# A change to a kernel

A Trainium2 kernel in Tile. Each change is traced through the code before it is run; then its result is given, and at the end why.

## The inputs

The reference program's inputs, by name, type and shape:

~~~text
x: float32 [1250, 512]
src: int32 [40000]
dst: int32 [40000]
L0_gnn_W_self: float32 [512, 512]
L0_gnn_W_neigh: float32 [512, 512]
L0_gnn_b: float32 [512]
L0_ffn_Wr_sp: float32 [512, 8]
L0_ffn_br_sp: float32 [8]
L0_ffn_Wr_fq: float32 [512, 8]
L0_ffn_br_fq: float32 [8]
L0_ffn_Ws1: float32 [512, 256]
L0_ffn_bs1: float32 [256]
L0_ffn_Ws2: float32 [256, 512]
L0_ffn_bs2: float32 [512]
L0_ffn_W1_sp: float32 [8, 512, 256]
L0_ffn_b1_sp: float32 [8, 256]
L0_ffn_W2_sp: float32 [8, 256, 512]
L0_ffn_b2_sp: float32 [8, 512]
L0_ffn_W1_fq: float32 [8, 512, 256]
L0_ffn_b1_fq: float32 [8, 256]
L0_ffn_W2_fq: float32 [8, 256, 512]
L0_ffn_b2_fq: float32 [8, 512]
L1_gnn_Wk: float32 [512, 256]
L1_gnn_bk: float32 [256]
L1_gnn_Wq: float32 [512, 256]
L1_gnn_bq: float32 [256]
L1_gnn_Wv: float32 [512, 256]
L1_gnn_bv: float32 [256]
L1_gnn_Wa: float32 [256, 512]
L1_gnn_ba: float32 [512]
L1_gnn_Wf: float32 [512, 512]
L1_gnn_bf: float32 [512]
L1_ffn_W_gate: float32 [512, 8]
L1_ffn_b_gate: float32 [8]
L1_ffn_W_thr: float32 [512, 1]
L1_ffn_b_thr: float32 [1]
L1_ffn_W_exp: float32 [8, 512, 512]
L1_ffn_b_exp: float32 [8, 512]
~~~

## The kernel

This version passes the check below. Parts that the changes do not touch are left out, as marked.

~~~python
from contextlib import ExitStack
import concourse.bass as bass
import concourse.tile as tile
from concourse import mybir
from concourse.bass import ds
from concourse.masks import make_identity
from concourse._compat import with_exitstack
FP = mybir.dt.float32
FR = mybir.dt.float32r
HP = mybir.dt.float16
I32 = mybir.dt.int32
U16 = mybir.dt.uint16
AF = mybir.ActivationFunctionType
OP = mybir.AluOpType
AX = mybir.AxisListType
PE = mybir.EngineType.PE
ACT = mybir.EngineType.Activation
DVE = mybir.EngineType.DVE
N = 1250
D = 512
E = 8
H = 8
DK = 32
NE = 40000
TP = 125
NT = N // TP
KD = D // 128
S = 2 * NT
OV = 2 * E
NB = OV + 16 + 2 * E
SE = E - 2
XB, XS = NT, 5
EPS = 1e-5
BANK = 512
NU = 5
NP = 1256
# ... lines 37 to 48 stand in the diff
    nc = tc.nc
    PS = bass.MemoryType.PSUM
    const = ctx.enter_context(tc.tile_pool(name="const", bufs=1))
    persist = ctx.enter_context(tc.tile_pool(name="persist", bufs=1))
    dram = ctx.enter_context(tc.tile_pool(name="dram", bufs=1, space=bass.MemoryType.DRAM))
    stage = ctx.enter_context(tc.tile_pool(name="stage", bufs=2))
    small = ctx.enter_context(tc.tile_pool(name="small", bufs=3))
    xnp = ctx.enter_context(tc.tile_pool(name="xnp", bufs=2))
    def tok(i):
        return slice(i * TP, (i + 1) * TP)
    def wide(i):
        return slice(i * TP, i * TP + 128)
    def split(hi, lo, src, engine=nc.vector):
        nc.scalar.copy(hi, src)
        return engine.tensor_tensor(lo, src, hi.bitcast(FP), OP.subtract)
    def fill(s, *parts):
        at, shapes = 0, []
        for m in parts:
            k, c = m.shape[0] // 128, m.shape[1]
            nc.sync.dma_start(s[:, at:at + k * c].rearrange("p (k c) -> p k c", k=k),
                              m.rearrange("(k p) c -> p k c", p=128))
            shapes.append((at, k, c))
            at += k * c
        return s, shapes
    def fetch(stage, *parts):
        return fill(stage.tile([128, KD * D], FP, name="ws", tag="ws"), *parts)
    def halves(fetched, which, dst, by_pool=False):
        s, shapes = fetched
        at, k, c = shapes[which]
        split(*dst, s[:, at:at + k * c].rearrange("p (k c) -> p k c", k=k), nc.gpsimd if by_pool else nc.vector)
        return dst
    def mm3(ps, lhs, rhs, start=True, stop=True):
        n = len(lhs)
        for q, ((lh, ll), (rh, rl)) in enumerate(zip(lhs, rhs)):
# ... lines 83 to 86 left out
    ident = const.tile([128, 128], FP, name="ident")
    make_identity(nc, ident)
    eps = const.tile([TP, 1], FP, name="eps")
    nc.gpsimd.memset(eps, EPS)
    identr = const.tile([128, 128], FR, name="identr")
    nc.vector.tensor_copy(identr, ident)
    x = persist.tile([TP, NT, D], FP, name="x")
    kept = const.tile([TP, NT, 2], FP, name="kept")
    big = [persist.tile([128, KD * D], FR, name=f"big{q}") for q in range(4)]
# ... lines 96 to 106 left out
    zeros = const.tile([128, D // 2], FP, name="zeros")
    nc.vector.memset(zeros, 0.0)
    def clear(q):
        b = OV + 4 * q
        nc.sync.dma_start(Ysd[b * 128:(b + 4) * 128, :].rearrange("(p b) (h c) -> p (b h) c", p=128, h=2),
                          zeros[:, None, :].to_broadcast([128, 8, D // 2]))
    CLEARED = [0, 1, 2, 3, 8, 9, 10]
# ... lines 114 to 122 left out
    nc.gpsimd.iota(e_i, pattern=[[1, E]], base=0, channel_multiplier=0)
# ... lines 124 to 130 left out
    def scales(mv, i=None):
        both = small.tile([TP, 2], FP, name="both") if i is None else kept[:, i, :]
        rstd, shift = both[:, 0:1], both[:, 1:2]
# ... lines 134 to 136 left out
    def stats(i, keep=False):
        return scales(sums(i)[0], i if keep else None)
    def normed(i, scales, by_vector=False, pool=None):
        xn = (pool or xnp).tile([TP, D], FP, name="xn")
        if by_vector:
            nc.vector.tensor_scalar(xn, x[:, i, :], scales[0], scales[1], op0=OP.mult, op1=OP.add)
            return xn
        nc.scalar.activation(xn, x[:, i, :], AF.Identity, bias=scales[1], scale=scales[0])
        return xn
    def transposed(hi, lo, src, psum):
        pt = psum.tile([128, KD, TP], FP, name="pt", tag="sm")
# ... lines 148 to 150 left out
    def rows126(pool, n):
        rows = [pool.tile([TP + 1, D], FR, name=f"xr{q}") for q in range(n)]
        for t in rows:
            nc.gpsimd.memset(t[96:].bitcast(FP), 0.0)
        return rows
    def brought(rows, src):
        r = rows[0]
        rows.append(rows.pop(0))
        nc.sync.dma_start(r[:TP].bitcast(FP), src)
        return r
    def features(r, psum):
        pt = psum.tile([128, KD, TP + 1], FR, name="ptr", tag="sm")
        for k in range(KD):
            nc.tensor.transpose(pt[:, k, :], r[:, k * 128:(k + 1) * 128], identr[:TP + 1, :TP + 1])
        return pt[:, :, :TP].bitcast(FP)
    def spread(i, rows, xt, psum):
        xn = normed(i, stats(i))
        if rows is not None:
            r = brought(rows, xn)
        nc.sync.dma_start(xnd[tok(i), :], xn)
        yield
        if rows is None:
            r = psum.tile([128, KD, TP], FP, name="pt", tag="sm")
            for k in range(KD):
                nc.tensor.transpose(r[:, k, :], xn[:, k * 128:(k + 1) * 128], ident[:TP, :TP])
            (nc.scalar.copy if i < NT - 1 else nc.vector.tensor_copy)(xt, r)
        else:
            nc.vector.tensor_copy(xt, features(r, psum))
        yield
        yield from routed(i, xt, psum)
    def routed(i, xt, psum):
        p = sm(psum, "plg")
# ... lines 183 to 185 left out
        q = slice(2 * i, 2 * i + 2)
        w = [TP, 2, E]
        nc.vector.tensor_tensor(lgt[:, q], p[:TP, :2 * E].rearrange("p (s e) -> p s e", s=2), br, OP.add)
        nc.vector.tensor_reduce(gate[:, q], lgt[:, q], AX.X, OP.max)
        nc.vector.tensor_tensor(dif[:, q], lgt[:, q], gate[:, q, None].to_broadcast(w), OP.subtract)
        nc.vector.tensor_scalar(lgt[:, q], dif[:, q], 0.0, -float(E), op0=OP.is_equal, op1=OP.mult)
        nc.vector.tensor_tensor(lgt[:, q], lgt[:, q], e_i[:, None, :].to_broadcast(w), OP.add)
        nc.vector.tensor_reduce(gate[:, q], lgt[:, q], AX.X, OP.min)
        nc.vector.tensor_tensor(O[:, i].rearrange("p (s e) -> p s e", s=2), lgt[:, q],
                                gate[:, q, None].to_broadcast(w), OP.is_equal)
        yield
    turned_last = []
    def turned(xg, xs, psum):
        pts = [psum.tile([128, KD, 128], FR, name="ptx", tag="sm") for b in range(2)]
        for b, pt in enumerate(pts):
            for k in range(KD):
                nc.tensor.transpose(pt[:, k, :], xg[:, b, k * 128:(k + 1) * 128], identr)
        for b, pt in enumerate(pts):
            r = split(*(t[:, :, b * 128:(b + 1) * 128] for t in xs), pt.bitcast(FP))
        turned_last[:] = [r.ins]
# ... lines 206 to 245 stand in the diff
    nc.sync.dma_start(b_gnn0, a["L0_gnn_b"][None, :].to_broadcast([TP, D]))
    nc.sync.dma_start(xnd[N:, :].rearrange("p (h c) -> p h c", h=2), zeros[:NU * 256 - N, None, :].to_broadcast([NU * 256 - N, 2, D // 2]))
    CTd = dram.tile([NT, TP, N], U16, name="CTd")
# ... lines 249 to 301 stand in the diff
                nc.gpsimd.memset(t[:, :, TP:].bitcast(FP), 0.0)
            transposed(h[:, :, :TP], l[:, :, :TP], xn, pss)
            return [(h[:, k, :], l[:, k, :]) for k in range(KD)]
        ws, ahead = [whole(0), whole(2)], {}
        def matrix(q):
            for k in range(KD):
# ... lines 308 to 315 stand in the diff
                for z, (l, r) in enumerate(((0, 0), (0, 1), (1, 0))):
                    nc.tensor.matmul(p, ahead[i][k][l], w[r][:, k, :], start=k + z == 0, stop=k + z == KD + 1)
                    if k + z < KD + 1:
                        yield
            if q == 0:
                split(XWh[:, i, :], XWl[:, i, :], p[:TP])
# ... lines 322 to 346 stand in the diff
            nc.sync.dma_start(xg.bitcast(FP), xnd[u * 256:(u + 1) * 256, :].rearrange("(b p) c -> p b c", p=128))
            return xg
        def unit_ready(u, units):
            if u == 0:
                return turned(units[0], small_pair(3, KD), pss)
            return turned(units[1], [t.rearrange("p b (h c) -> p (b h) c", h=2) for t in units[:2]], pss)
        def router_constants():
            room = fetched[0][0][:TP, 2 * BANK:]
            cols_i = room[:, :128].bitcast(I32)
            nc.gpsimd.iota(cols_i, pattern=[[1, 128]], base=0, channel_multiplier=0)
            cols = room[:, 128:256]
            nc.vector.tensor_copy(cols, cols_i)
            ones, below = (room[:, 256 + 64 * q:256 + 64 * (q + 1)].bitcast(HP)[:, :TP] for q in range(2))
            nc.gpsimd.memset(ones, 1.0)
            nc.gpsimd.affine_select(below, ones, pattern=[[1, TP]], compare_op=OP.is_gt, fill=0.0,
                                    base=0, channel_multiplier=-1)
            tri = room[:, 384:640].rearrange("p (e f) -> p e f", e=2 * E)
            nc.gpsimd.memset(tri, 1.0)
            nc.gpsimd.affine_select(tri, tri, pattern=[[1, 2 * E], [-1, 2 * E]], compare_op=OP.is_ge, fill=0.0,
                                    base=0, channel_multiplier=0)
            node_i = room[:, 640:640 + S].bitcast(I32)
            nc.gpsimd.iota(node_i, pattern=[[TP, NT], [0, 2]], base=0, channel_multiplier=1)
            node = room[:, 680:680 + S // 2].bitcast(HP)
            nc.vector.tensor_copy(node, node_i)
            return cols_i, cols, ones, below, tri, node
        def prefetched():
# ... lines 373 to 380 stand in the diff
            nc.vector.reciprocal(rdeg, rdeg)
            nc.gpsimd.tensor_tensor(x[:, j, :], x[:, j, :], b_gnn0, OP.add)
# ... lines 383 to 427 stand in the diff
                        ct = ctp.tile([TP, N], U16, name="ct")
                        degs = small.tile([TP, 3], FP, name="degs")
                        nc.vector.memset(degs, 0.0)
                        for b, i0 in enumerate(range(0, NT, 4)):
                            ni = min(4, NT - i0)
                            pt = psct.tile([128, 4, 126], FR, name="ptc")
                            for i in range(ni):
                                nc.tensor.transpose(pt[:, i, :], C[:, i0 + i, wide(j)], identr[:126, :126])
                            nc.scalar.activation(
                                ct[:, i0 * TP:(i0 + ni) * TP].rearrange("p (i q) -> p i q", q=TP),
                                pt[:TP, :ni, :TP].bitcast(FP), AF.Copy, accum_out=degs[:, b:b + 1])
                        nc.sync.dma_start(CTd[j], ct)
                        deg = small.tile([TP, 1], FP, name="deg")
                        nc.vector.tensor_reduce(deg, degs, AX.X, OP.add)
                        pa = sm(pss, "pa")
                        for i in range(NT):
                            for q, xw in enumerate((XWh, XWl)):
                                nc.tensor.matmul(pa, C[:TP, i, wide(j)], xw[:, i, :],
                                                 start=(i + q == 0), stop=(i + q == NT))
                            if i in (3, 7) and j > 1:
                                next(parts[j - 2])
                            if i in (1, 5) and j == NT - 1:
                                early_xs.append(unit_ready(len(early_xs), units))
                            if i == NT - 1 and j == NT - 1:
                                next(parts[j - 1])
                        parts.append(finish(j, pa[:TP], deg, rows if j < NT - 2 else None))
                        if j < NT - 1:
                            next(parts[j])
                        if j == NT - 3:
                            units, early_xs = [unit_rows(u) for u in range(3)], []
                        if j == NT - 2:
                            units.append(unit_rows(3))
        with cond.Else():
# ... lines 461 to 489 stand in the diff
                                             start=(c == 0), stop=(c == EC - 1))
                    flat = pc.rearrange("p b c -> p (b c)")[:, :N]
                    ct = cp.tile([TP, N], U16, name="sct")
                    nc.vector.tensor_copy(ct, flat)
                    nc.sync.dma_start(CTd[j], ct)
                    deg = small.tile([TP, 1], FP, name="sdeg")
                    nc.vector.tensor_reduce(deg, ct, AX.X, OP.add)
                    pa = sm(pss, "spa")
                    for i in range(NT):
                        pt = sm(pss, "sptc")
                        both = xnp.tile([TP, D], FP, name="both", tag="xn")
                        cf, ci_ = both[:, :TP], both[:, 128:128 + TP]
                        nc.vector.tensor_copy(cf, ct[:, tok(i)])
                        nc.tensor.transpose(pt[:TP, :TP], cf, ident[:TP, :TP])
                        nc.vector.tensor_copy(ci_, pt[:TP, :TP])
# ... lines 505 to 519 stand in the diff
        n = sum(r.shape[0] for r in rows)
        s = xnp.tile([n, D], FP, name="stk", tag="xn")
        at = 0
        for r in rows:
            nc.sync.dma_start(s[at:at + r.shape[0]], r)
            at += r.shape[0]
        t = pool.tile([96, D], FR, name=name)
        nc.vector.memset(t.bitcast(FP), 0.0)
        for q in (0, 64):
            nc.scalar.copy(t[q:q + n], s)
        nc.vector.tensor_tensor(t[32:32 + n], s, t[:n].bitcast(FP), OP.subtract)
        return t
    def stacked_gates(pool, G, n, psum, name):
        t = pool.tile([96, NP], FR, name=name)
        nc.gpsimd.memset(t.bitcast(FP), 0.0)
        for i0 in range(0, NT, 4):
            ni = min(4, NT - i0)
            pt = psum.tile([128, BANK], FP, name="ptg", tag="sm")
            for i in range(ni):
                nc.tensor.transpose(pt[:n, tok(i)], G[:, i0 + i, :], ident[:TP, :TP])
            src, c = pt[:n, :ni * TP], slice(i0 * TP, (i0 + ni) * TP)
            for q in range(2):
                nc.scalar.copy(t[32 * q:32 * q + n, c], src)
            nc.vector.tensor_tensor(t[64:64 + n, c], src, t[:n, c].bitcast(FP), OP.subtract)
# ... lines 544 to 546 left out
    bp = bctx.enter_context(tc.tile_pool(name="bp", bufs=1))
    pss = psctx.enter_context(tc.tile_pool(name="bps", bufs=8, space=PS))
    with ExitStack() as ph:
        stage2 = ph.enter_context(tc.tile_pool(name="bstage", bufs=2))
        stages = [stage2, stage2, stage, stage]
        ep = ph.enter_context(tc.tile_pool(name="ep", bufs=2))
        b1 = bp.tile([128, 2 * E + 1, 2], FP, name="b1")
        nc.sync.dma_start(b1.rearrange("p e m -> p (e m)"), a["b1_cols"])
        list_i = bp.tile([128, NB], I32, name="list_i")
        regs2 = bp.tile([1, 9], I32, name="regs2")
        hsh, hsl = (bp.tile([128, 2, NU * 256], FR, name=n) for n in ("hsh", "hsl"))
        def rows_of(cols):
            xg = room_for_rows()
            for q in range(2):
                nc.gpsimd.indirect_dma_start(xg[:, q, :].bitcast(FP), None, xnd[:, :],
                                             bass.IndirectOffsetOnAxis(ap=cols[:, q:q + 1], axis=0))
            return xg
        def new_turned(xg):
            return turned(xg, [ep.tile([128, KD, 256], FR, name=f"xs{q}", tag=f"xs{q}") for q in range(2)], pss)
        def pair(pool):
            return [pool.tile([128, 2, D], FR, name=n, tag=n) for n in ("wh1", "wl1")]
        def first_product(xs, w1, bias, h=None, lo=nc.vector, ms=range(2)):
# ... lines 569 to 579 left out
        def second_product(h, w2, dst, in_two=False):
# ... lines 581 to 605 left out
        fp = fr.enter_context(tc.tile_pool(name="fp", bufs=1))
# ... lines 607 to 623 left out
        with tc.high_priority():
# ... lines 625 to 653 left out
            first = fp.tile([TP, 2, S], FP, name="first")
# ... lines 655 to 702 left out
        def of_any(ex, st):
            bias = ep.tile([128, 2], FP, name="bias", tag="bias")
# ... lines 705 to 708 left out
        why = dict(min_val=0, skip_runtime_bounds_check_because="clamped above")
# ... lines 710 to 727 left out
        def first(z):
# ... lines 729 to 733 left out
        with tc.For_i(1, n_ov, 1) as k:
            ex = nc.values_load(regs2[0:1, ds(k + 1, 1)], engines=SPe, max_val=2 * E - 1, **why)
            f, bias = of_any(ex, stage)
# ... lines 737 to 777 left out
    THIRDS = [(0, 500, 4), (500, 500, 4), (1000, 250, 2)]
# ... lines 779 to 785 left out
    def queries(t, pr):
        c0, n, _ = THIRDS[t]
# ... lines 788 to 795 left out
    with ExitStack() as fr:
        f2 = fr.enter_context(tc.tile_pool(name="df2", bufs=3, side="right"))
        fp = fr.enter_context(tc.tile_pool(name="dfp", bufs=1, side="right"))
# ... lines 799 to 806 left out
        ready, parts, last = {}, {}, []
# ... lines 808 to 821 left out
        def normal(i):
            with tc.issue_after(last[0]):
                rstd, shift = scales(parts[i])
# ... lines 825 to 829 left out
        def queries_keys(t, q, m):
            c0, n, _ = THIRDS[t]
            w = COLS[t]
            c = slice(c0, c0 + n)
            dst = (Qd, Kd)[q]
# ... lines 835 to 838 left out
            hi, lo = (f2.tile([128, 500], FR, name=nm)[:, :n] for nm in ("qh", "ql"))
# ... lines 840 to 888 left out
    gc = gctx.enter_context(tc.tile_pool(name="gc", bufs=1, side="right"))
    e1 = octx.enter_context(tc.tile_pool(name="de1", bufs=1, side="right"))
    e2 = octx.enter_context(tc.tile_pool(name="de2", bufs=2, side="right"))
    psc = lctx.enter_context(tc.tile_pool(name="dpsc", bufs=3, space=PS))
    pso = lctx.enter_context(tc.tile_pool(name="dpso", bufs=2, space=PS))
    def counts(t, j):
        c0, n, _ = THIRDS[t]
# ... lines 896 to 898 left out
    steps = [(t, pr, j) for t in range(3) for pr in range(H // 2) for j in range(NT)]
# ... lines 900 to 902 left out
    def part(w, f, k):
        src = f[0][:, k * D:(k + 1) * D]
# ... lines 905 to 911 left out
    def score(s):
        t, pr, j = steps[s]
        c0, n, _ = THIRDS[t]
# ... lines 915 to 968 left out
    def out_a(t, f, bank):
# ... lines 970 to 980 left out
        hi, lo = (o[:, f, :n] for o in o1[t])
# ... lines 982 to 999 left out
    def prepared_gates():
# ... lines 1001 to 1013 left out
        ints = gc.tile([TP, 128], I32, name="gints")
        nc.gpsimd.iota(ints, pattern=[[1, 128]], base=0, channel_multiplier=0)
        g["cols"] = gc.tile([TP, 128], FP, name="gcols")
        nc.vector.tensor_copy(g["cols"], ints)
# ... lines 1018 to 1022 left out
        nc.gpsimd.iota(nint, pattern=[[TP, NT]], base=0, channel_multiplier=1)
        g["node"] = gc.tile([TP, NT], HP, name="gnode")
        nc.vector.tensor_copy(g["node"], nint)
        g["ones"], g["below"] = (gc.tile([TP, TP], HP, name=f"g{n}") for n in ("ones", "below"))
        nc.gpsimd.memset(g["ones"], 1.0)
        nc.gpsimd.affine_select(g["below"], g["ones"], pattern=[[1, TP]], compare_op=OP.is_gt, fill=0.0,
                                base=0, channel_multiplier=-1)
        g["tri"] = gc.tile([1, SE, SE], FP, name="gtri")
        nc.gpsimd.memset(g["tri"], 1.0)
        nc.gpsimd.affine_select(g["tri"], g["tri"], pattern=[[1, SE], [-1, SE]], compare_op=OP.is_ge, fill=0.0,
                                base=0, channel_multiplier=0)
# ... lines 1034 to 1037 left out
    later = []
    for s, (t, pr, j) in enumerate(steps):
# ... lines 1040 to 1058 left out
        if j == NT - 1:
# ... lines 1060 to 1065 left out
            if pr == 3 and t < 2:
                later = [[]] * t + [[(out_a, f) for f in range(KD)]] + [[(out_f, u), (out_f, u + 1)] for u in (0, 2) if t == 0]
# ... lines 1068 to 1073 left out
    with ExitStack() as ph:
        lp = ph.enter_context(tc.tile_pool(name="lp", bufs=1))
        xctx = ExitStack()
        fx = xctx.enter_context(tc.tile_pool(name="fx", bufs=4, side="right"))
        pss = ph.enter_context(tc.tile_pool(name="lps", bufs=8, space=PS))
# ... lines 1079 to 1085 left out
        def weights(f, dst, by_pool=False):
            hi, lo = dst
            for k in range(KD):
                src = f[0][:, k * D:(k + 1) * D]
# ... lines 1090 to 1095 left out
        def turn(i):
            xn = normed(i, (kept[:, i, 0:1], kept[:, i, 1:2]), i % 2, fx)
            nc.sync.dma_start(xn2d[tok(i), :], xn)
            transposed(xTh[:, :, tok(i)], xTl[:, :, tok(i)], xn, pss)
        def logits(t):
# ... lines 1101 to 1107 left out
            def rest():
# ... lines 1109 to 1114 left out
        def gating(i0, i1):
# ... lines 1116 to 1118 left out
            mx, den = (lp.tile([TP, NT], FP, name=nm)[:, :n] for nm in (f"gmx{i0}", f"gden{i0}"))
# ... lines 1120 to 1173 left out
        for add in adds:
# ... lines 1175 to 1177 left out
        qp = ph.enter_context(tc.tile_pool(name="gq", bufs=1))
        q2 = ph.enter_context(tc.tile_pool(name="gq2", bufs=2))
        shape = [TP, NT, SE]
        pr = pss.tile([TP, NT + 1, SE], FP, name="gprk", tag="sm")
        nc.tensor.matmul(pr, gs["below"], O, start=True, stop=False)
        for i in range(NT):
            nc.tensor.matmul(pr[:, i + 1:], gs["ones"], O[:, i:i + 1, :].to_broadcast([TP, NT - i, SE]),
                             start=False, stop=(i == NT - 1))
# ... lines 1186 to 1200 left out
        nc.vector.tensor_tensor(B, B, gs["node"][:, :, None, None].to_broadcast([TP, NT, SE, XB]), OP.mult)
# ... lines 1202 to 1213 left out
        first = qp.tile([TP, SE], FP, name="gfirst")
        nc.vector.tensor_scalar(first, gs["cols"][:, :SE], XB * 128.0, None, op0=OP.mult)
# ... lines 1216 to 1223 left out
        nc.vector.tensor_tensor(tm, gs["tri"], more[:, None, :].to_broadcast([1, SE, SE]), OP.mult)
# ... lines 1225 to 1235 left out
        nc.vector.tensor_tensor(un, gs["cols"][0:1, :MAXB], un, OP.subtract)
        nc.vector.scalar_tensor_tensor(un, ex, float(XB), un, op0=OP.mult, op1=OP.add)
# ... lines 1238 to 1245 left out
        def turned(xg):
            pt = pss.tile([128, KD, 128], FR, name="gptx", tag="sm")
# ... lines 1248 to 1281 left out
        nxt, _ = turned(got.pop(0))
        dense(0, w, 5)()
        why = dict(min_val=0, skip_runtime_bounds_check_because="clamped above")
# ... lines 1285 to 1293 left out
        for at, (e, b) in enumerate(units):
# ... lines 1295 to 1299 left out
            with tc.issue_after(r.ins):
                while len(back) > 4 or back and not waiting:
                    combine(*back.pop(0))
            for _ in range(2):
                if waiting:
                    back.append(fetched_back(*waiting.pop(0)))
            if b == 1:
                w_after = weights(w_next[e + 2], whole((e + 1) % 2 * 2))
                if e + 3 < E:
                    w_next.append(fetch(stage, a["L1_ffn_W_exp"][e + 3]))
# ... lines 1310 to 1314 left out
            if b == XS - 1:
                w_cur = w_after
                for i in range(2 * e, min(NT, 2 * e + 2)):
                    p = sm(pss, "pb")
# ... lines 1319 to 1322 left out
        for i in range(NT):
# ... lines 1324 to 1327 left out
                combine(*fetched_back(*waiting.pop(0)))
            dense(E - 1, w_cur, i)()
            nc.sync.dma_start(out[tok(i), :], x[:, i, :])
    gctx.close()
_OUT = (N, D)
def kernel(**inputs):
    import numpy as _np
    import concourse.bacc as _bacc
    import concourse.tile as _tile
    from concourse import mybir as _mybir
    from concourse.bass_utils import run_bass_kernel_spmd as _run
    v = {n: _np.asarray(x) for n, x in inputs.items()}
    def cols(b):
        return b.reshape(b.shape[0], -1, 128).transpose(2, 0, 1)
    v["W_selfT"] = v.pop("L0_gnn_W_self").T
    v["W_neighT"] = v.pop("L0_gnn_W_neigh").T
    b1 = cols(_np.concatenate([v.pop("L0_ffn_bs1")[None], v.pop("L0_ffn_b1_sp"), v.pop("L0_ffn_b1_fq")]))
    v["b1_rows"] = b1.transpose(1, 0, 2)
    v["b1_cols"] = b1.reshape(128, -1)
    for q in (1, 2):
# ... lines 1348 to 1353 stand in the diff
        x = _np.ascontiguousarray(x)
        arrays[f"in_{name}_dram"] = x
        args[name] = nc.dram_tensor(f"in_{name}_dram", x.shape, _mybir.dt.from_np(x.dtype),
                                    kind="ExternalInput").ap()
    out = nc.dram_tensor("out_0_dram", _OUT, _mybir.dt.float32, kind="ExternalOutput").ap()
    with _tile.TileContext(nc) as tc:
        kernel_body(tc, args, out)
    r = _run(nc, [arrays], core_ids=[0])
    return r.results[0]["out_0_dram"]
~~~

## The check

Each version is built for the chip and then run in the instruction-level simulator with its race detector on. The run must end, and the outputs must be finite and agree with the reference within bounds. A version can fail by a data race, a semaphore race, a deadlock, NaN or inf, wrong values, a read of memory that it has not written, or a refusal by the build. The simulator fills memory that was never written with NaN and refuses most reads of bytes that still belong to an earlier tile. Tile gives a tile its slot at its first write; tiles of one tag take their slots in the order in which the code first writes them, while other ready work may be reordered; a deadlock over slots is found when the kernel is built. The race detector takes semaphore waits and drains, with what follows from them, as order. Queue order serves between TensorE's matmuls and transposes, except in the row-tile case below; on another engine it does not order a compute instruction's write after an earlier compute instruction's read, whatever the distance. It also counts as data races, when nothing orders them, two engines on one PSUM bank and 32-partition quadrant, reads included; two matmuls from different row tiles of one tiling mode into one bank and quadrant; and two Pool instructions in which different Q7 cores both read or both write the same 16 partitions, the cores being counted from each operand's start partition. A wait on an engine's compute instruction covers its earlier compute instructions. Most reads of SBUF or PSUM bytes last written under another tensor's name are refused, padding included.

## Change 1, to the kernel above

~~~diff
--- before.py
+++ after.py
@@ -37,12 +37,35 @@
 GC = 5
 GE = GC * TP
 NG = NE // GE
+SEG = 3
 EC = NE // TP
-CW = 12
-W = 50
-NC = N + W
 SAME = 4096 // GE - 1
-NSTEP = KD + NT * (6 * KD + 1)
+G0 = 3
+NSTEP = NT * (6 * KD + 1)
+def windows():
+    res = []
+    for g in range(NG):
+        chunks, reach = [], 0
+        for c in range(GC):
+            a = SEG if g >= NG // 2 and c >= SEG else 0
+            u = (g * GE + a * TP) / NE
+            k, k1 = (c - a) * TP, (c - a + 1) * TP - 1
+            def rise(edges):
+                return 2 * N * (u + 0.01 * (1 - u)) * edges / NE + N * (edges / NE) ** 2
+            lo = max(0, int(2 * N * u * max(0.0, k - 4 * k ** 0.5) / NE) - 1)
+            w = int(rise(k1 + 4 * k1 ** 0.5)) + 3 - lo
+            at = a and int(rise(a * TP + 5 * (a * TP) ** 0.5)) + 2
+            chunks.append((a, lo, w))
+            reach = max(reach, at + lo + w)
+        res.append((min(max(26, reach + reach % 2), BANK // NT & ~1), chunks))
+    return res
+PLAN = windows()
+for _g in range(0, NG, 4):
+    PLAN[_g:_g + 4] = [(max(w for w, _ in PLAN[_g:_g + 4]), cs) for _, cs in PLAN[_g:_g + 4]]
+CW = max(w for _, cs in PLAN for _, _, w in cs)
+WM = max(w for w, _ in PLAN)
+LATEST = [min(w - max([lo + n for a, lo, n in cs if a] or [0]) for w, cs in PLAN[g & ~3:(g & ~3) + 4]) for g in range(NG)]
+NC = N + WM
 MAGIC = 1.5 * 2.0 ** 23
 @with_exitstack
 def kernel_body(ctx: ExitStack, tc: tile.TileContext, a: dict, out: bass.AP):
@@ -206,40 +229,53 @@
         return xs
     def sm(psum, name):
         return psum.tile([128, BANK], FP, name=name, tag="sm")
-    regs = const.tile([1, NG * GC + 1], I32, name="regs")
+    regs = const.tile([1, 2 * NG + 1], I32, name="regs")
     gctx = ExitStack()
     gp = gctx.enter_context(tc.tile_pool(name="gp", bufs=1))
     rot = gctx.enter_context(tc.tile_pool(name="rot", bufs=2))
     C = gp.tile([126, NT, NC], FR, name="C")
-    cj = gp.tile([TP, TP, GC], HP, name="cj")
+    cj = gp.tile([TP, NT * CW, GC], HP, name="cj")
+    identh = gp.tile([NG, NG], HP, name="identh")
+    nc.gpsimd.tensor_copy(identh, ident[:NG, :NG])
     cells = gp.tile([TP, 2, NG, GC], HP, name="cells")
     b_gnn0 = gp.tile([TP, D], FP, name="b_gnn0")
     xwp = gctx.enter_context(tc.tile_pool(name="xwp", bufs=1))
     XWh = xwp.tile([TP, NT, D], FR, name="XWh")
     XWl = xwp.tile([TP, NT, D], FR, name="XWl")
+    def quarters(m):
+        return [m[k * 128:(k + 1) * 128, :] for k in range(KD)]
     pre_ctx = ExitStack()
     pre = pre_ctx.enter_context(tc.tile_pool(name="pre", bufs=1))
     ids_i = pre.tile([NG, 2, GE], I32, name="ids_i")
+    plan = pre.tile([NG, 2 * GC + 1], FP, name="plan")
     nc.sync.dma_start(ids_i[:, 1, :], a["dst"].rearrange("(g e) -> g e", e=GE))
-    nc.scalar.dma_start(ids_i[:, 0, :], a["src"].rearrange("(g e) -> g e", e=GE))
+    nc.sync.dma_start(ids_i[:, 0, :], a["src"].rearrange("(g e) -> g e", e=GE))
+    nc.sync.dma_start(plan, a["plan"])
     nc.sync.dma_start(x[:, 0, :], a["x"][tok(0), :])
-    fetched = [fetch(stage, a[n]) for n in ("W_neighT", "W_selfT")]
-    for i in range(1, NT):
+    fetched = [fetch(stage, *quarters(a["W_neighT"]))]
+    nc.sync.dma_start(x[:, 1, :], a["x"][tok(1), :])
+    fetched.append(fetch(stage, *quarters(a["W_selfT"])))
+    for i in range(2, NT):
         nc.sync.dma_start(x[:, i, :], a["x"][tok(i), :])
     shift = pre.tile([NG, 1], FP, name="shift")
     nc.gpsimd.memset(shift, -0.496)
     root = pre.tile([TP, 1], FP, name="root")
     nc.scalar.sqrt(root, eps)
-    ci = pre.tile([TP, TP], I32, name="ci")
-    nc.gpsimd.iota(ci, pattern=[[1, TP]], base=0, channel_multiplier=0)
-    nc.vector.memset(C[:, 0, :].bitcast(FP), 0.0)
+    ci = rot.tile([TP, D], I32, name="ci", tag="xh")[:, :NT * CW]
+    nc.gpsimd.iota(ci, pattern=[[1, NT * CW]], base=0, channel_multiplier=0)
     nc.gpsimd.memset(C[:, 5:, :].bitcast(FP), 0.0)
+    def cleared(i, engine):
+        engine(C[:, i, :], zeros[:126, 0:1].to_broadcast([126, NC]))
+    cleared(0, nc.vector.tensor_copy)
+    cleared(1, nc.vector.tensor_copy)
+    cleared(4, nc.vector.tensor_copy)
+    hi = pre.tile([NG, GE], FP, name="hi")
     with tc.high_priority():
-        hi = pre.tile([NG, GE], FP, name="hi")
-        nc.scalar.activation(hi, ids_i[:, 0, :], AF.Identity, bias=shift, scale=1.0 / TP)
-    for i in range(1, 5):
-        nc.scalar.copy(C[:, i, :], zeros[:126, 0:1].to_broadcast([126, NC]))
-    nc.scalar.copy(cj, ci[:, :, None].to_broadcast([TP, TP, GC]))
+        hi_made = nc.scalar.activation(hi, ids_i[:, 0, :], AF.Identity, bias=shift, scale=1.0 / TP)
+    with tc.issue_after(hi_made.ins):
+        cleared(2, nc.scalar.copy)
+        cleared(3, nc.scalar.copy)
+        nc.scalar.copy(cj, ci[:, :, None].to_broadcast([TP, NT * CW, GC]))
     for s, n in enumerate(("sp", "fq")):
         nc.sync.dma_start(wr[:, :, s, :], a[f"L0_ffn_Wr_{n}"].rearrange("(k p) e -> p k e", p=128))
         nc.sync.dma_start(br[:, s, :], a[f"L0_ffn_br_{n}"][None, :].to_broadcast([TP, E]))
@@ -249,53 +285,70 @@
     with gctx as ph:
         pss = ph.enter_context(tc.tile_pool(name="pss", bufs=4, space=PS))
         dst4 = ids_i[:, 1, :].rearrange("g (c e) -> g c e", e=TP)
-        lo, dl = (pre.tile([NG, GE], FP, name=n) for n in ("lo", "dl"))
+        dl = pre.tile([NG, GE], FP, name="dl")
         dl4 = dl.rearrange("g (c e) -> g c e", e=TP)
-        fl = pre.tile([NG, GC + 3], FP, name="fl")
-        first, offs, top, bad1 = fl[:, 0:1], fl[:, 1:GC + 1], fl[:, GC + 1:GC + 2], fl[:, GC + 2:]
-        mx = pre.tile([NG, GC], FP, name="mx")
-        ext = pre.tile([NG, 4], FP, name="ext")
+        lo, cell = (pre.tile([NG, GE], HP, name=n) for n in ("lo", "cell"))
+        fl = pre.tile([NG, 4], FP, name="fl")
+        first, at, top, raw = (fl[:, q:q + 1] for q in range(4))
+        seg = pre.tile([NG, 1], FP, name="seg")
+        begin = pre.tile([NG, GC], FP, name="begin")
         nc.vector.tensor_copy(first, dst4[:, 0, 0:1])
-        nc.vector.tensor_tensor(dl4, dst4, dst4[:, :, 0:1].to_broadcast([NG, GC, TP]), OP.subtract)
-        nc.vector.tensor_scalar(offs, dst4[:, :, 0], first, None, op0=OP.subtract)
-        nc.vector.tensor_reduce(mx, dl4, AX.X, OP.max)
-        nc.vector.tensor_reduce(ext[:, 1:2], dl, AX.X, OP.min)
-        nc.vector.tensor_reduce(ext[:, 0:1], mx, AX.X, OP.max)
-        nc.vector.tensor_reduce(ext[:, 2:3], offs, AX.X, OP.max)
-        nc.vector.tensor_reduce(ext[:, 3:4], offs, AX.X, OP.min)
-        nc.vector.tensor_tensor(mx, mx, offs, OP.add)
-        nc.vector.tensor_scalar(ext[:, 0:1], ext[:, 0:1], CW - 0.5, None, op0=OP.is_gt)
-        nc.vector.tensor_scalar(ext[:, 1:2], ext[:, 1:2], -0.5, None, op0=OP.is_lt)
-        nc.vector.tensor_scalar(ext[:, 2:3], ext[:, 2:3], W - CW + 0.5, None, op0=OP.is_gt)
-        nc.vector.tensor_scalar(ext[:, 3:4], ext[:, 3:4], -0.5, None, op0=OP.is_lt)
-        nc.vector.tensor_reduce(top, mx, AX.X, OP.max)
-        nc.vector.tensor_reduce(bad1, ext, AX.X, OP.max)
-        nc.vector.tensor_tensor(top, top, first, OP.add)
-        pf = pss.tile([1, GC + 2, NG], FP, name="pf", tag="sm")
-        for q, c in enumerate([0] + list(range(2, GC + 3))):
-            nc.tensor.transpose(pf[:, q, :], fl[:, c:c + 1], ident[:NG, :NG])
+        nc.vector.tensor_copy(seg, dst4[:, SEG, 0:1])
+        half = slice(NG // 2, NG)
+        nc.vector.tensor_scalar(begin, plan[:, :GC], first, None, op0=OP.add)
+        nc.vector.tensor_scalar(begin[half, SEG:], plan[half, SEG:GC], seg[half], None, op0=OP.add)
+        nc.vector.tensor_tensor(dl4, dst4, begin[:, :, None].to_broadcast([NG, GC, TP]), OP.subtract)
+        nc.vector.tensor_tensor(raw, seg, first, OP.subtract)
+        nc.vector.tensor_scalar(at, raw, 0.0, plan[:, 2 * GC:], op0=OP.max, op1=OP.min)
+        pf = pss.tile([1, 3, NG], FP, name="pf", tag="sm")
+        for q in range(2):
+            nc.tensor.transpose(pf[:, q, :], fl[:, q:q + 1], ident[:NG, :NG])
         nc.vector.tensor_scalar(hi, hi, MAGIC, MAGIC, op0=OP.add, op1=OP.subtract)
         nc.vector.scalar_tensor_tensor(lo, hi, -float(TP), ids_i[:, 0, :], op0=OP.mult, op1=OP.add)
-        nc.vector.scalar_tensor_tensor(dl, hi, float(CW), dl, op0=OP.mult, op1=OP.add)
-        frow = pre.tile([1, GC + 2, NG], FP, name="frow")
-        nc.scalar.copy(frow, pf)
-        nc.vector.tensor_copy(regs[:, :NG], pf[:, 0, :])
-        nc.vector.tensor_copy(regs[:, NG:NG * GC].rearrange("p (g c) -> p c g", c=GC - 1), pf[:, 1:GC, :])
-        for q, t in enumerate((lo, dl)):
-            pj = pss.tile([TP, GC, NG], FP, name="pj", tag="sm")
+        cell_made = nc.vector.scalar_tensor_tensor(cell, hi, float(CW), dl, op0=OP.mult, op1=OP.add)
+        nc.vector.tensor_copy(regs[:, :2 * NG].rearrange("p (q g) -> p q g", q=2), pf[:, :2, :])
+        for q, t in enumerate((lo, cell)):
+            pj = pss.tile([TP, GC, NG], HP, name="pj", tag="sm")
             for c in range(GC):
-                nc.tensor.transpose(pj[:, c, :], t[:, c * TP:(c + 1) * TP], ident[:NG, :NG])
-            nc.scalar.copy(cells[:, 1 - q].rearrange("p g c -> p c g"), pj)
-        bad = pre.tile([1, 3, NG], FP, name="bad")
-        nc.gpsimd.memset(bad, 0.0)
-        nc.vector.tensor_copy(bad[:, 0, :], frow[:, GC + 1, :])
-        nc.vector.tensor_tensor(bad[:, 1, :NG - 1], frow[:, GC, :NG - 1], frow[:, 0, 1:], OP.is_gt)
-        nc.vector.tensor_tensor(bad[:, 2, :NG - SAME], frow[:, 0, :NG - SAME], frow[:, 0, SAME:], OP.is_ge)
-        flag = pre.tile([1, 1], FP, name="flag")
-        nc.vector.tensor_reduce(flag, bad.rearrange("p a b -> p (a b)"), AX.X, OP.max)
-        nc.vector.tensor_copy(regs[:, NG * GC:], flag)
+                nc.tensor.transpose(pj[:, c, :], t[:, c * TP:(c + 1) * TP], identh)
+            (nc.scalar.copy, nc.vector.tensor_copy)[q](cells[:, 1 - q].rearrange("p g c -> p c g"), pj)
+        def checked():
+            mx, mn = (pre.tile([NG, GC], FP, name=n) for n in ("mx", "mn"))
+            ext = pre.tile([NG, 4], FP, name="ext")
+            out_ = pre.tile([NG, GC], FP, name="out_")
+            with tc.issue_after(cell_made.ins):
+                nc.vector.tensor_reduce(mx, dl4, AX.X, OP.max)
+                nc.vector.tensor_reduce(mn, dl4, AX.X, OP.min)
+            yield
+            yield
+            nc.vector.tensor_tensor(out_, mx, plan[:, GC:2 * GC], OP.is_gt)
+            nc.vector.tensor_reduce(ext[:, 0:1], out_, AX.X, OP.max)
+            nc.vector.tensor_scalar(mn, mn, -0.5, None, op0=OP.is_lt)
+            nc.vector.tensor_reduce(ext[:, 1:2], mn, AX.X, OP.max)
+            nc.vector.memset(ext[:, 2:], 0.0)
+            nc.vector.tensor_tensor(ext[half, 2:3], raw[half], at[half], OP.not_equal)
+            nc.vector.tensor_tensor(mx, mx, begin, OP.add)
+            nc.vector.tensor_reduce(top, mx, AX.X, OP.max)
+            nc.vector.tensor_reduce(raw, ext, AX.X, OP.max)
+            pt = pss.tile([1, 2, NG], FP, name="pt_", tag="sm")
+            for q in range(2):
+                nc.tensor.transpose(pt[:, q, :], fl[:, 2 + q:3 + q], ident[:NG, :NG])
+            rest = pre.tile([1, 2, NG], FP, name="rest")
+            begun_ = pre.tile([1, NG], FP, name="begun_")
+            nc.vector.tensor_copy(rest, pt)
+            with tc.issue_after(cell_made.ins):
+                nc.vector.tensor_copy(begun_, regs[:, :NG])
+            bad = pre.tile([1, 3, NG], FP, name="bad")
+            nc.vector.memset(bad, 0.0)
+            nc.vector.tensor_copy(bad[:, 0, :], rest[:, 1, :])
+            nc.vector.tensor_tensor(bad[:, 1, :NG - 1], rest[:, 0, :NG - 1], begun_[:, 1:], OP.is_gt)
+            nc.vector.tensor_tensor(bad[:, 2, :NG - SAME], begun_[:, :NG - SAME], begun_[:, SAME:], OP.is_ge)
+            flag = pre.tile([1, 1], FP, name="flag")
+            nc.vector.tensor_reduce(flag, bad.rearrange("p a b -> p (a b)"), AX.X, OP.max)
+            nc.vector.tensor_copy(regs[:, 2 * NG:], flag)
+            yield
         def prepared(i):
-            xn = normed(i, stats(i))
+            xn = normed(i, stats(i), by_vector=i < 2)
             h = rot.tile([128, KD, 128], FR, name="xh")
             l = rot.tile([128, KD, 128], FR, name="xl")
             for t in (h, l):
@@ -308,8 +361,8 @@
                 part = fetched[q][0][:, k * D:(k + 1) * D]
                 hi, lo = (t[:, k, :] for t in ws[q])
                 nc.scalar.copy(hi, part)
-                nc.gpsimd.tensor_tensor(lo, part, hi.bitcast(FP), OP.subtract)
-                yield
+                r = nc.gpsimd.tensor_tensor(lo, part, hi.bitcast(FP), OP.subtract)
+            return r.ins
         def by_matrix(i, q):
             p, w = sm(pss, f"p{q}"), ws[q]
             for k in range(KD):
@@ -322,25 +375,22 @@
             else:
                 nc.scalar.copy(x[:, i, :], p[:TP])
             yield
-        def begun():
-            ahead[0] = prepared(0)
-            yield from matrix(0)
         def steps():
+            ahead[1] = prepared(1)
             yield from by_matrix(0, 0)
-            ahead[1] = prepared(1)
-            yield
-            yield from matrix(1)
+            yield from by_matrix(1, 0)
             yield from by_matrix(0, 1)
             for i in range(1, NT):
-                yield from by_matrix(i, 0)
+                if i > 1:
+                    yield from by_matrix(i, 0)
                 if i + 1 < NT:
                     ahead[i + 1] = prepared(i + 1)
-                    yield
                 yield from by_matrix(i, 1)
-        for _ in begun():
-            pass
-        pre_ctx.close()
-        rows = rows126(xwp, 2)
+        with tc.issue_after(cell_made.ins), tc.issue_after(hi_made.ins):
+            ahead[0] = prepared(0)
+        with tc.issue_after(hi_made.ins):
+            matrix(0)
+            with_w = matrix(1)
         xts = [fetched[0][0][:, q * BANK:q * BANK + KD * TP].rearrange("p (k c) -> p k c", k=KD) for q in range(2)]
         def unit_rows(u):
             xg = room_for_rows()
@@ -373,8 +423,8 @@
             f_sh = fetched[1][0], [(0, KD, 256), (KD * 256, 2, D)]
             fill(fetched[1][0], a["L0_ffn_Ws1"], a["L0_ffn_Ws2"])
             return f_sh, halves(f_sh, 0, small_pair(2, KD), by_pool=True)
-        def finish(j, pa, deg, rows=rows):
-            xo = rot.tile([TP, D], FP, name="xo")
+        def finish(j, pa, deg, rows):
+            xo = rot.tile([TP, D], FP, name="xo", tag="xh")
             nc.sync.dma_start(xo, a["x"][tok(j), :])
             rdeg = small.tile([TP, 1], FP, name="rdeg")
             nc.vector.tensor_scalar(rdeg, deg, 1.0, None, op0=OP.max)
@@ -383,45 +433,52 @@
             nc.vector.scalar_tensor_tensor(x[:, j, :], pa, rdeg, x[:, j, :], op0=OP.mult, op1=OP.add)
             nc.vector.scalar_tensor_tensor(x[:, j, :], x[:, j, :], 0.0, xo, op0=OP.max, op1=OP.add)
             return spread(j, rows, xts[j % 2], pss)
-        bad_v = nc.values_load(regs[0:1, NG * GC:], min_val=0, max_val=1,
+        with tc.tile_pool(name="oh", bufs=4) as oh, tc.tile_pool(name="ohj", bufs=3) as ohj, \
+                tc.tile_pool(name="psc", bufs=4, space=PS) as psc:
+            work, checks = steps(), checked()
+            why = dict(min_val=0, skip_runtime_bounds_check_because="all of these are in range")
+            def load_regs(at, engines, most):
+                _, v = nc.values_load_multi_w_load_instructions(regs[0:1, at:at + 4], engines=engines, max_val=most, **why)
+                return list(v)
+            for g in range(NG):
+                w, chunks = PLAN[g]
+                n = max(c[2] for c in chunks)
+                if g % 8 == 7 and g // 8 < 7:
+                    clear(CLEARED[g // 8])
+                if g % 4 == 0:
+                    base = load_regs(g, [PE, ACT], N - 1)
+                    if g >= NG // 2:
+                        later = load_regs(NG + g, [PE], LATEST[g])
+                shape = [TP, NT, n, GC]
+                J = ohj.tile([TP, NT * CW * GC], HP, name="J")[:, :NT * n * GC].rearrange("p (i d c) -> p i d c", d=n, c=GC)
+                nc.vector.tensor_tensor(
+                    J, cj.rearrange("p (i d) c -> p i d c", d=CW)[:, :, :n, :],
+                    cells[:, 0, g, None, None, :].to_broadcast(shape), OP.is_equal)
+                L = oh.tile([TP, TP, GC], HP, name="L")
+                nc.vector.tensor_tensor(
+                    L, cj[:, :TP], cells[:, 1, g, None, :].to_broadcast([TP, TP, GC]), OP.is_equal)
+                win = C[:TP, :, ds(base[g % 4], w)]
+                pc = psc.tile([TP, BANK], FP, name="pc")[:, :NT * w].rearrange("p (i d) -> p i d", d=w)
+                nc.tensor.matmul(pc, identr[:TP, :TP], win, start=True, stop=False)
+                for c, (a_, o, m) in enumerate(chunks):
+                    dst = pc[:, :, o:o + m] if not a_ else pc[:, :, ds(later[g % 4] + o, m)]
+                    nc.tensor.matmul(dst, L[:, :, c], J[:, :, :m, c], start=False, stop=c == GC - 1)
+                nc.scalar.copy(win, pc)
+                if g > 3:
+                    next(checks, None)
+                for _ in range(max(0, (g + 1 - G0) * NSTEP // (NG - G0)) - max(0, (g - G0) * NSTEP // (NG - G0))):
+                    next(work, None)
+            for _ in work:
+                pass
+        f_sh, ws1 = prefetched()
+        with tc.issue_after(with_w):
+            cols_i, cols, ones, below, tri, node = router_constants()
+        pre_ctx.close()
+        rows = rows126(ph.enter_context(tc.tile_pool(name="rp", bufs=1)), 2)
+        bad_v = nc.values_load(regs[0:1, 2 * NG:], min_val=0, max_val=1,
                                skip_runtime_bounds_check_because="an indicator")
         with tc.If(bad_v == 0) as cond:
             with ExitStack() as arm:
-                with tc.tile_pool(name="oh", bufs=4) as oh, \
-                        tc.tile_pool(name="psc", bufs=4, space=PS) as psc:
-                    work = steps()
-                    why = dict(min_val=0, skip_runtime_bounds_check_because="checked before the branch")
-                    def load_regs(at, n, engines, most):
-                        _, v = nc.values_load_multi_w_load_instructions(
-                            regs[0:1, at:at + n], engines=engines, max_val=most, **why)
-                        return list(v)
-                    for g in range(NG):
-                        if g % 8 == 7 and g // 8 < 7:
-                            clear(CLEARED[g // 8])
-                        if g % 4 == 0:
-                            base = load_regs(g, 4, [PE, ACT], N - 1)
-                            offs = load_regs(NG + g * (GC - 1), 4 * (GC - 1), [PE], W - CW)
-                        J = oh.tile([TP, NT, CW, GC], HP, name="J")
-                        shape = [TP, NT, CW, GC]
-                        nc.vector.tensor_tensor(
-                            J, cj[:, :NT * CW].rearrange("p (i d) c -> p i d c", d=CW),
-                            cells[:, 0, g, None, None, :].to_broadcast(shape), OP.is_equal)
-                        L = oh.tile([TP, TP, GC], HP, name="L")
-                        nc.vector.tensor_tensor(
-                            L, cj, cells[:, 1, g, None, :].to_broadcast([TP, TP, GC]), OP.is_equal)
-                        win = C[:TP, :, ds(base[g % 4], W)]
-                        pc = psc.tile([TP, NT, W], FP, name="pc")
-                        nc.tensor.matmul(pc, identr[:TP, :TP], win, start=True, stop=False)
-                        for c in range(GC):
-                            dst = pc[:, :, :CW] if c == 0 else pc[:, :, ds(offs[g % 4 * (GC - 1) + c - 1], CW)]
-                            nc.tensor.matmul(dst, L[:, :, c], J[:, :, :, c], start=False, stop=c == GC - 1)
-                        nc.scalar.copy(win, pc)
-                        for _ in range((g + 1) * NSTEP // NG - g * NSTEP // NG):
-                            next(work, None)
-                    for _ in work:
-                        pass
-                f_sh, ws1 = prefetched()
-                cols_i, cols, ones, below, tri, node = router_constants()
                 with tc.tile_pool(name="ctp", bufs=2) as ctp, tc.tile_pool(name="psct", bufs=4, space=PS) as psct:
                     parts = []
                     for j in range(NT):
@@ -461,29 +518,23 @@
             with ExitStack() as arm:
                 cp = arm.enter_context(tc.tile_pool(name="scp", bufs=1))
                 psc = arm.enter_context(tc.tile_pool(name="spsc", bufs=1, space=PS))
-                for _ in steps():
-                    pass
-                flats = [cp.tile([TP, N + 6], HP, name=f"flat{q}") for q in range(3)]
-                cols = flats[2]
-                ids = fetched[1][0][:TP, :2 * EC].rearrange("p (q c) -> p q c", q=2)
-                ints = fetched[0][0][:TP].bitcast(I32)
-                ids2 = ints[:, :2 * EC].rearrange("p (q c) -> p q c", q=2)
+                flats = [cp.tile([TP, N], HP, name=f"flat{q}") for q in range(3)]
+                col = flats[2]
+                ids = cp.tile([TP, 2, EC], FP, name="ids")
+                ints = cp.tile([TP, 2, EC], I32, name="ints")
                 for q, n in enumerate(("src", "dst")):
-                    nc.sync.dma_start(ids2[:, q, :], a[n].rearrange("(p c) -> p c", p=TP))
-                nc.vector.tensor_copy(ids, ids2)
-                cols_i = ints[:, 2 * EC:2 * EC + N + 6]
-                nc.gpsimd.iota(cols_i, pattern=[[1, N + 6]], base=0, channel_multiplier=0)
-                nc.vector.tensor_copy(cols[:, :N + 6], cols_i)
+                    nc.sync.dma_start(ints[:, q, :], a[n].rearrange("(p c) -> p c", p=TP))
+                nc.vector.tensor_copy(ids, ints)
+                for i in range(NT):
+                    nc.vector.tensor_scalar(col[:, tok(i)], cols[:TP, :TP], float(i * TP), None, op0=OP.add)
                 oh = arm.enter_context(tc.tile_pool(name="soh", bufs=2))
-                for q in CLEARED:
-                    clear(q)
                 for j in range(NT):
                     pc = psc.tile([TP, 3, BANK], FP, name="spc")
                     for c in range(EC):
                         od = oh.tile([TP, TP], HP, name="od")
-                        nc.vector.tensor_scalar(od, cols[:, tok(j)], ids[:, 1, c:c + 1], None, op0=OP.is_equal)
+                        nc.vector.tensor_scalar(od, col[:, tok(j)], ids[:, 1, c:c + 1], None, op0=OP.is_equal)
                         os_ = flats[c % 2][:, :N]
-                        nc.vector.tensor_scalar(os_, cols[:, :N], ids[:, 0, c:c + 1], None, op0=OP.is_equal)
+                        nc.vector.tensor_scalar(os_, col, ids[:, 0, c:c + 1], None, op0=OP.is_equal)
                         for b in range(3):
                             w = min(BANK, N - b * BANK)
                             nc.tensor.matmul(pc[:, b, :w], od, os_[:, b * BANK:b * BANK + w],
@@ -505,15 +556,13 @@
                         for q, xw in enumerate((XWh, XWl)):
                             nc.tensor.matmul(pa[:TP], ci_, xw[:, i, :].bitcast(FP),
                                              start=(i + q == 0), stop=(i + q == NT))
-                    parts = finish(j, pa[:TP], deg)
+                    parts = finish(j, pa[:TP], deg, rows)
                     if j < NT - 1:
                         next(parts)
                         next(parts)
                     if j < NT - 2:
                         next(parts)
                 nxg[0] = 0
-                f_sh, ws1 = prefetched()
-                cols_i, cols, ones, below, tri, node = router_constants()
                 units = [unit_rows(u) for u in range(4)]
                 early_xs = [unit_ready(u, units) for u in range(2)]
     def stacked_rows(pool, rows, name):
@@ -1348,6 +1397,8 @@
         v[f"W{q}_all"] = _np.concatenate([v.pop(f"L0_ffn_W{q}_{s}") for s in ("sp", "fq")])
     for n in ("bq", "bk", "ba"):
         v[f"{n}_cols"] = cols(v.pop(f"L1_gnn_{n}")[None])[:, 0]
+    v["plan"] = _np.array([[c[1] for c in cs] + [c[2] - 0.5 for c in cs] + [LATEST[g]]
+                           for g, (_, cs) in enumerate(PLAN)], _np.float32)
     nc = _bacc.Bacc("TRN2", target_bir_lowering=False, num_devices=1)
     arrays, args = {}, {}
     for name, x in v.items():
~~~

### Trace

1. The hunks in order.
   - Constants: `windows()`, `PLAN`, `CW`, `WM`, `LATEST`, `NC`, `NSTEP`.
   - Setup: `regs` shrinks to 129 words, `cj` becomes [TP, NT*CW, GC], and `identh` and `plan` are new. Weights come in quarters, `ci` moves under tag `xh`, and `C` is cleared by several engines.
   - Index hunk: fp16 `lo`/`cell`, columns `first/at/top/raw`, and the generator `checked()`.
   - Steps: `begun` is gone and `matrix` is no longer a generator.
   - `finish`: `xo` takes tag `xh`, and `rows` moves to pool `rp`.
   - The counting loop, `prefetched()` and `router_constants()` leave the `If`.
   - `Else` gets its own `ids`, `ints` and `col`.
   - Host: `v["plan"]`.

2. Plan numbers. NG = 64.
   - g=0, c=4: `rise(724)` is 0.86, so lo=0 and w=3.
   - g=31, c=4: lo=11, w=14, reach 25, so the window is 26.
   - g=63, c=2: lo=10, `rise(451)` = 27.9, w=20. For c=4, a=3: lo=3, w=19, at=31, reach 53, capped at 50.
   - So CW=20, WM=50 and NC=1300. The cap keeps NT*w at 500 of the 512 fp32 in a bank.
   - `LATEST` near the end is about 50-22=28. The column `later + o + m` stays at or below w, because `LATEST` is the minimum over the four groups that share a window. Base at most 1249 plus 50 stays inside NC.

3. Is `cj[:, :TP]` long enough? NT*CW = 200, which is at least 125. `ci` takes 200 of 512 words. `J` is 10*n*5 elements from a tile of 1000, and its view uses d=n while `cj` uses d=CW. The compared value is i*20+d against `hi*CW+dl`, so the cell labels match. The matmul then reads `J[:, :, :m, c]` into [TP, 10, m], with equal shapes on both sides.

4. fp16 exactness: `lo` is 0..124. `cell` is below 200 when good and below 2048 in size otherwise. `dl` stays fp32 for the checks. Each `pj` transpose writes fp16 in a run of 64, starting at a multiple of 128 bytes. By the Trainium skill's PSUM page, a 2-byte transpose places every element correctly when runs are even in length and word-aligned. `identh` is a Pool copy of `ident`, SBUF to SBUF, which is legal. Input, identity and output are all fp16.

5. Chunk starts. `begin` is written whole, then rows 32..63 from column 3 are rewritten with `seg`. Both inputs start at partition 32. `at` is clamped to 0..LATEST. `ext[half, 2:3]` flags `raw != at`, so a clamped value reaches `bad`. Columns 2 and 3 of `ext` are memset before the reduce. `plan` has 5+5+1 = 11 columns, as does its tile.

6. Registers. `regs[:, :128]` is written from `pf[:, :2, :]`, exactly the two planes transposed; the third plane is never read. The last `load_regs` reads NG+60..NG+63. Flag word 128 is written by `checked()` before `values_load`. Does the generator end? It has three yields and is advanced at g=4, 5, 6 and later; g=6 runs through the flag copy. `raw` is overwritten only after `at` and the comparison have used it.

7. Data that break the plan now run the loop before the branch. A stray `cell` matches no label or a wrong one, so `C` is wrong, but every address is clamped or is a node id. `Else` rebuilds counts from `a[n]` and never reads `C`. Its `XWh`, `XWl` and `x` come from `work`, drained before the branch on both paths. The seven `clear` calls fire at g=7..55.

8. Slots of tag `xh`, two of them. First writes go `ci`, `xh0`, `xh1`, `xh2`, and so on. `xh1` waits for the `cj` copy on ScalarE, which depends only on the iota and follows `hi_made`. `xh2` needs `xh0` released: `by_matrix(0,1)` precedes it. `xh3` needs `xh1`: `by_matrix(1,1)` precedes it. `xo` comes after all of them. No cycle appears. Every `issue_after` points to an instruction already traced whose inputs do not rest on the block.

9. Step count: `by_matrix` yields 11+1, so 24 per node tile against 25 budgeted. PSUM: `pss` 4 and `psc` 4 make 8 banks; `Else` has 4+3. `pt_` in tag `sm` falls between products, with one open product at most beside it.

10. Reused memory. `router_constants` writes `fetched[0]` from column 1024, after the Pool subtractions of `matrix(0)` and `matrix(1)`. `xts` stays below column 1024, so `finish` does not overwrite `cols`. `Else` formerly overwrote both stages; its new `ids` and `ints` are its own tiles. `cols[:TP, :TP]` holds 0..124, and adding i*125 gives at most 1249, exact in fp16. `prefetched()` writes `big` halves after the last product of `work`, an access Tile orders.

11. Is `C` fully written before the first window? Planes 0, 1, 4 by VectorE, 2, 3 by ScalarE, 5..9 by Pool memset: all ten, over 126 rows and NC columns. The rows from `rows126` have 96..125 memset, then DMA writes 0..124, so row 125 is finite.

12. SBUF bytes while `pre`, `oh` and `ohj` are open together.
    - `x` 20480, `big` 32768, `ident`+`identr` 1024, `zeros` 1024, `stage` 16384, `xnp` 4096.
    - `C` 52000, `XWh`+`XWl` 40960, `b_gnn0` 2048, `cj` 2000, `cells` 1280, `rot` 8192. Subtotal 182256.
    - `identh` 128. `pre`: 5024+2528*2+1280*2 plus about 1900 of small tiles, about 14500. `oh` is 4*1250 and `ohj` 3*2000, about 11200 padded. Sum about 208100.
    - `regs`, `wr`, `br`, the router tiles and the `small` pool add perhaps 3800, about 211900 of about 212,800. Some of these declarations are left out, so the exact total cannot be formed. The printed lines do not exceed the limit.

13. Would the moved loop race? Each window is read by TensorE and written by ScalarE through a register offset on `C`, one tensor that Tile tracks. `pc` sits alone in its bank, and the copy follows the last matmul. First start, then accumulation into the same bank, with `start=False` after it, keeps one group per bank.

14. Weighing. No certain fault emerges. The chief remaining risk is the build running out of SBUF in step 12; next comes a planning error, which the flag in step 5 would route to `Else`. The riskiest new access is `pc[:, :, ds(later[g % 4] + o, m)]`, closed by the `min` with `plan[:, 2 * GC:]`. The forecast is a pass.

Verdict before the run: it passes the check (chance of passing: 72 in 100).

### Result

The version passed the check.

## Why change 1 passed

A near version read memory that it had not written, or went out of bounds:

~~~text
RuntimeError: Attempt to read data for sbuf tensor C_108 (id: 25) accessed memory that's partially uninitialized
~~~

From that version to this one (the hunks that bear on the fault; 7 others are left out):

~~~diff
--- before.py
+++ after.py
@@ -269,9 +269,12 @@
     cleared(0, nc.vector.tensor_copy)
     cleared(1, nc.vector.tensor_copy)
+    cleared(4, nc.vector.tensor_copy)
     hi = pre.tile([NG, GE], FP, name="hi")
-    nc.scalar.activation(hi, ids_i[:, 0, :], AF.Identity, bias=shift, scale=1.0 / TP)
-    nc.scalar.copy(cj, ci[:, :, None].to_broadcast([TP, NT * CW, GC]))
-    cleared(2, nc.scalar.copy)
-    cleared(3, nc.scalar.copy)
+    with tc.high_priority():
+        hi_made = nc.scalar.activation(hi, ids_i[:, 0, :], AF.Identity, bias=shift, scale=1.0 / TP)
+    with tc.issue_after(hi_made.ins):
+        cleared(2, nc.scalar.copy)
+        cleared(3, nc.scalar.copy)
+        nc.scalar.copy(cj, ci[:, :, None].to_broadcast([TP, NT * CW, GC]))
     for s, n in enumerate(("sp", "fq")):
         nc.sync.dma_start(wr[:, :, s, :], a[f"L0_ffn_Wr_{n}"].rearrange("(k p) e -> p k e", p=128))
~~~

The change replaces the old clearing of `C`. The passing kernel cleared plane 0 with `nc.vector.memset`, planes 1 to 4 with `for i in range(1, 5)` and planes 5 to 9 with `nc.gpsimd.memset(C[:, 5:, :]...)`. The new version keeps the last line and makes five separate `cleared` calls. VectorE takes planes 0, 1 and 4, and ScalarE takes 2 and 3. Each call writes 126 rows by NC columns, so all ten planes are written before use.

The near version has calls for 0, 1, 2 and 3 only. Plane 4 has no writer before the windows. Its message names `C_108` as "partially uninitialized". The first reader is likely the identity matmul at g=0, whose operand is `win = C[:TP, :, ds(base[g % 4], w)]` and so spans every plane. The message does not name the instruction. `cleared(4, nc.vector.tensor_copy)` is the line that closes it. The other edits in the printed hunk change only priority and issue order, and write no byte of plane 4; the 7 hunks left out are said not to bear on the fault.

The deciding rule comes from the check and its message: most reads of memory never written are refused, as this read of `C` was. Each window copies itself back through `pc`, so coverage must be complete before the first group. Tile orders accesses that exist, but it cannot supply a missing clear.

The trace in hindsight. The forecast was right. Step 11 decided it: it asked whether `C` is written before the first window and listed planes 0, 1, 4, then 2, 3, then 5 to 9, which is ten. That is the line the near version lacks. Step 14 instead named `pc[:, :, ds(later[g % 4] + o, m)]` as the riskiest access; the `min` with `plan[:, 2 * GC:]` does bound it.

The plan figures (w=20 for g=63, window 50), 24 yields against 25, and the subtotal of 182256 bytes all recount. Step 12 rested on left-out declarations, and step 10 on the unprinted `small_pair` for where the halves go. The passing build settles the open space and slot doubts, and the run settles the ordering doubts for the simulator; neither settles a chip run.

To carry over. When one loop or range that clears a tensor is split into separate calls on several engines, list every plane with its writer and compare the list with the widest first read.
